# A change to a kernel

A Trainium2 kernel in Tile. Each change is traced through the code before it is run; then its result is given, and at the end why.

## The kernel

This version passes the check below.

~~~python
from contextlib import ExitStack
import concourse.bass as bass
import concourse.tile as tile
from concourse import mybir
from concourse.masks import make_identity
from concourse._compat import with_exitstack
F32 = mybir.dt.float32
AF = mybir.ActivationFunctionType
ALU = mybir.AluOpType
AX = mybir.AxisListType
PSUM = bass.MemoryType.PSUM
P = 128
H = 8
HF = 16
EPS = 1e-5
TINY = 1e-24
class InOrder:
    def __init__(self, tc, engine):
        self._tc, self._engine = tc, engine
    def __getattr__(self, name):
        method = getattr(self._engine, name)
        return lambda *args, **kw: self._tc.keep_in_program_order(method(*args, **kw))
@with_exitstack
def gated_block_kernel(
    ctx: ExitStack,
    tc: tile.TileContext,
    x: bass.AP,
    cx: bass.AP,
    g_xattn: bass.AP,
    g_ffn: bass.AP,
    ln_g: bass.AP,
    ln_b: bass.AP,
    w_in: bass.AP,
    wp_w1: bass.AP,
    wp_b1: bass.AP,
    wp_ln_g: bass.AP,
    wp_ln_b: bass.AP,
    wp_w2: bass.AP,
    wp_b2: bass.AP,
    w_out: bass.AP,
    b_out: bass.AP,
    Wq: bass.AP,
    Wk: bass.AP,
    Wv: bass.AP,
    Wo: bass.AP,
    Wff: bass.AP,
    out: bass.AP,
):
    nc = tc.nc
    B, S, D = x.shape
    M = cx.shape[1]
    NT = S // P
    NTOK = B * S
    NCTX = B * M
    GB = 4
    HD = H * P
    const = ctx.enter_context(tc.tile_pool(name="const", bufs=1))
    pa = ctx.enter_context(tc.tile_pool(name="pa", bufs=2))
    sw = ctx.enter_context(tc.tile_pool(name="sw", bufs=1))
    dram = ctx.enter_context(tc.tile_pool(name="dram", bufs=2, space=bass.MemoryType.DRAM))
    ps = ctx.enter_context(tc.tile_pool(name="ps", bufs=3, space=PSUM))
    ps_s = ctx.enter_context(tc.tile_pool(name="ps_s", bufs=2, space=PSUM))
    ps_z = ctx.enter_context(tc.tile_pool(name="ps_z", bufs=1, space=PSUM))
    pe, act, dve, pool = (
        InOrder(tc, e) for e in (nc.tensor, nc.scalar, nc.vector, nc.gpsimd)
    )
    x_v = x.rearrange("b (p t) d -> p b t d", t=NT)
    o_v = out.rearrange("b (p t) d -> p b t d", t=NT)
    c_v = cx.rearrange("b m d -> (b m) d")
    ident = const.tile([P, P], F32, name="ident")
    make_identity(nc, ident)
    ones = const.tile([P, P], F32, name="ones")
    dve.memset(ones, 1.0)
    nhalf = const.tile([P, 16], F32, name="nhalf")
    dve.memset(nhalf, -0.5)
    nquart = const.tile([P, H], F32, name="nquart")
    dve.memset(nquart, -0.25)
    phalf = const.tile([H, 1], F32, name="phalf")
    dve.memset(phalf, 0.5)
    gcol = const.tile([P, 2], F32, name="gcol")
    bcol = const.tile([P, 2], F32, name="bcol")
    with nc.allow_non_contiguous_dma(reason="256 values, once"):
        act.dma_start(out=gcol, in_=ln_g.rearrange("(c p) -> p c", p=P))
        act.dma_start(out=bcol, in_=ln_b.rearrange("(c p) -> p c", p=P))
    gates = const.tile([P, 2], F32, name="gates")
    act.dma_start(out=gates[:, 0:1], in_=g_xattn.partition_broadcast(P))
    act.dma_start(out=gates[:, 1:2], in_=g_ffn.partition_broadcast(P))
    winT = const.tile([P, 2, HD], F32, name="winT")
    woutT = const.tile([P, H, D], F32, name="woutT")
    ffw = {}
    for name in ("q", "k", "v"):
        ffw[name] = const.tile([P, 2, D], F32, name=f"w_{name}")
    w_of = const.tile([P, 2, 2 * D], F32, name="w_of")
    kT_all = const.tile([P, 2, NCTX], F32, name="kT_all")
    mv_x = const.tile([P, B * NT, 2], F32, name="mv_x")
    rstd_x = const.tile([P, B * NT], F32, name="rstd_x")
    nmr_x = const.tile([P, B * NT], F32, name="nmr_x")
    aw = const.tile([P, 2, H], F32, name="aw")
    tg = const.tile([P, 2], F32, name="tg")
    def rsqrt_of(r, v):
        rows, n = v.shape
        pool.tensor_tensor(r, v, nhalf[0:rows, 0:n], ALU.pow)
    def rsqrt(src, v, n, tag, rows=P, least=None):
        r = src.tile([rows, n], F32, tag=tag, name=tag)
        if least is None:
            pool.tensor_scalar(r, v, EPS, None, ALU.add)
        else:
            pool.tensor_scalar(r, v, least, None, ALU.max)
        rsqrt_of(r, r)
        return r
    def mm_tile():
        return ps.tile([P, 512], F32, tag="mm", name="mm")
    def head_stats(src, rows, n, tag):
        st = pa.tile([rows, n, 6], F32, tag=f"{tag}st", name=f"{tag}st")
        for i in range(n):
            dve.bn_stats(st[:, i, :], src(i))
        t = pa.tile([rows, 4, n], F32, tag=f"{tag}t", name=f"{tag}t")
        s, d, m2, n2 = (t[:, i, :] for i in range(4))
        dve.tensor_tensor(s, st[:, :, 1], st[:, :, 4], ALU.add)
        dve.tensor_tensor(d, st[:, :, 1], st[:, :, 4], ALU.subtract)
        dve.tensor_tensor(m2, st[:, :, 2], st[:, :, 5], ALU.add)
        dve.scalar_tensor_tensor(d, d, P / 4.0, d, ALU.mult, ALU.mult)
        dve.scalar_tensor_tensor(s, s, P / 4.0, s, ALU.mult, ALU.mult)
        dve.tensor_tensor(m2, m2, d, ALU.add)
        dve.tensor_tensor(n2, m2, s, ALU.add)
        dve.tensor_scalar(d, m2, P - 1.0, None, ALU.add)
        dve.reciprocal(d, d)
        return m2, n2, d
    def transpose_in(src):
        pt = mm_tile()
        for t in range(NT):
            for c in range(2):
                pe.transpose(
                    pt[:, c * S + t * P : c * S + (t + 1) * P],
                    src[:, t, c * P : (c + 1) * P],
                    ident,
                )
        return pt
    fvx = []
    nrx = const.tile([P, 4, 2 * H], F32, name="nrx")
    kept = [{} for _ in range(B)]
    given = set()
    def run(b, stage, *which):
        key = (b, stage.__name__, which)
        if key not in given:
            given.add(key)
            stage(b, *which)
    def load_x(b):
        xt = pa.tile([P, NT, D], F32, tag="x", name="x", bufs=8)
        nc.sync.dma_start(out=xt, in_=x_v[:, b])
        return xt
    def load_queries(b):
        kept[b]["x"] = load_x(b)
    def norm_inputs(b):
        xn = sw.tile([P, NT, D], F32, tag="wf_n", name="xn")
        for t in range(NT):
            i = b * NT + t
            pool.tensor_scalar(
                xn[:, t, :], kept[b]["x"][:, t, :], mv_x[:, i, 0:1], rstd_x[:, i : i + 1],
                ALU.subtract, ALU.mult,
            )
        kept[b]["xn"] = xn
    def transpose_inputs(b):
        k = kept[b]
        pt = transpose_in(k["xn"])
        xT = pa.tile([P, 2, S], F32, tag="xTc", name="xTc", bufs=1)
        for c in range(2):
            dve.tensor_scalar(
                xT[:, c, :], pt[:, c * S : (c + 1) * S], gcol[:, c : c + 1],
                bcol[:, c : c + 1], ALU.mult, ALU.add,
            )
        k["xTc"] = xT
    def halves_due(b):
        def least(b):
            return 2 * ((min(b, B - 1) * M + M - 1) // P + 1)
        return max(least(b), (least(b) + least(b + 1) + 1) // 2) if b >= 0 else 0
    def key_features(b):
        for half in range(halves_due(b - 1), halves_due(b)):
            i, hh = half // 2, half % 2
            rows = min(P, NCTX - i * P)
            if not fvx:
                for tag in ("wA", "wB"):
                    t = sw.tile([P, 2, HD], F32, tag=tag, name="fvx")
                    fvx.extend(t[:, j, :] for j in range(2))
            fv = fvx[i % 4][0:rows]
            pf = mm_tile()
            for c in range(2):
                pe.matmul(
                    pf[0:rows, :], lhsT=kT_all[:, c, i * P : i * P + rows],
                    rhs=winT[:, c, hh * 512 : (hh + 1) * 512],
                    start=(c == 0), stop=(c == 1),
                )
            act.copy(fv[:, hh * 512 : (hh + 1) * 512], pf[0:rows, :])
    def measure_keys(b):
        for i in range(halves_due(b - 1) // 2, halves_due(b) // 2):
            rows = min(P, NCTX - i * P)
            fv = fvx[i % 4][0:rows]
            nr = nrx[0:rows, i % 4, :]
            m2, n2, rt = head_stats(lambda h: fv[:, h * P : (h + 1) * P], rows, H, "k")
            pool.tensor_tensor(nr[:, 0:H], n2, nquart[0:rows], ALU.pow)
            dve.scalar_tensor_tensor(nr[:, H : 2 * H], m2, P - 1.0, rt, ALU.min, ALU.mult)
    def align_keys(b):
        k = kept[b]
        k["fv"] = sw.tile([P, 4, D], F32, tag="ct", name="fv", bufs=2).rearrange(
            "p a d -> p (a d)"
        )[0:M]
        k["nr"] = pa.tile([M, 2 * H], F32, tag="nr", name="nr")
        at = 0
        while at < M:
            i, row = divmod(b * M + at, P)
            n = min(P - row, M - at)
            nc.sync.dma_start(out=k["fv"][at : at + n], in_=fvx[i % 4][row : row + n])
            nc.sync.dma_start(out=k["nr"][at : at + n], in_=nrx[row : row + n, i % 4, :])
            at += n
    MA = 64
    MR = M - MA
    SL = MA + 32
    def weigh_keys(b):
        k = kept[b]
        k["dk"] = pa.tile([M, H // 2, 2, SL], F32, tag="dk", name="dk", bufs=1)
        pool.tensor_tensor(k["nr"], k["nr"], aw[0:M].rearrange("p w h -> p (w h)"), ALU.mult)
    def scale_keys(b):
        k = kept[b]
        dve.tensor_tensor(
            k["dk"],
            eyes.unsqueeze(1).to_broadcast([M, H // 2, 2, SL]),
            k["nr"][:, 0:H].rearrange("m (g i) -> m g i", i=2).unsqueeze(3).to_broadcast(
                [M, H // 2, 2, SL]
            ),
            ALU.mult,
        )
        for i in range(2):
            dve.tensor_copy(
                k["dk"][:, :, i, M + 16 * i], k["nr"][:, H + i : 2 * H : 2]
            )
    def transpose_keys(b, hh):
        k = kept[b]
        if hh == 0:
            k["fvT"] = pa.tile([P, H, SL], F32, tag="fvT", name="fvT", bufs=2)
        pt = mm_tile()
        for i in range(4):
            h = hh * 4 + i
            pe.matmul(
                pt[:, i * SL : (i + 1) * SL], lhsT=k["fv"][:, h * P : (h + 1) * P],
                rhs=k["dk"][:, h // 2, h % 2, :], start=True, stop=True,
            )
        out = k["fvT"][:, hh * 4 : hh * 4 + 4, :].rearrange("p h m -> p (h m)")
        (act.copy if hh == 0 else dve.tensor_copy)(out, pt[:, 0 : 4 * SL])
    def paired(pt, k, pair, rhs):
        for c in range(2):
            for i in range(2):
                h = 4 * pair + 2 * c + i
                pe.matmul(
                    pt[MA * i : MA * (i + 1), c * S : (c + 1) * S],
                    lhsT=k["fvT"][:, h, 0:MA], rhs=rhs(h), start=True, stop=True,
                )
    def key_outputs(b, pair):
        k = kept[b]
        if "vw" not in k:
            k["vw"] = pa.tile([P, 5, D], F32, tag="vw", name="vw", bufs=2)
        pg = mm_tile()
        if pair < 2:
            paired(pg, k, pair, lambda h: woutT[:, h, :])
            out = k["vw"][:, 2 * pair : 2 * pair + 2, :].rearrange("p g c -> p (g c)")
            (act.copy if pair == 0 else dve.tensor_copy)(out, pg)
            return
        for i in (1, 0):
            for j in range(4):
                n = 32 if i else MR + 1
                pe.matmul(
                    pg[32 * j : 32 * j + n, 0:D], lhsT=k["fvT"][:, 2 * j + i, MA : MA + n],
                    rhs=woutT[:, 2 * j + i, :], start=(i == 1), stop=(i == 0),
                )
        dve.tensor_tensor(k["vw"][:, 4, :], pg[:, 0:D], bias_t, ALU.add)
    def query_ratios(b):
        k = kept[b]
        k["s"] = pa.tile([P, 5, S], F32, tag="s", name="s", bufs=1)
        k["pr"] = mm_tile()
        for t in range(NT):
            pe.matmul(
                k["pr"][:, t * P : (t + 1) * P], lhsT=qrps[b % 2][t].rearrange("p h w -> p (h w)"),
                rhs=ident, start=(t == 0), stop=False,
            )
    def query_scores(b, pair):
        k = kept[b]
        if pair < 2:
            pg = mm_tile()
            paired(pg, k, pair, lambda h: k["fqT"][:, :, h, :])
            out = k["s"][:, 2 * pair : 2 * pair + 2, :].rearrange("p g q -> p (g q)")
            (act.copy if pair == 0 else dve.tensor_copy)(out, pg)
            return
        pg = k.pop("pr")
        for i in range(2):
            for j in range(4):
                n = MR + 16 * i
                pe.matmul(
                    pg[32 * j : 32 * j + n, 0:S], lhsT=k["fvT"][:, 2 * j + i, MA : MA + n],
                    rhs=k["fqT"][:, :, 2 * j + i, :], start=False, stop=(i == 1),
                )
        act.copy(k["s"][:, 4, :], pg[:, 0:S])
    def query_features(b, t, hh):
        k = kept[b]
        if hh == 0:
            k["fq", t] = pa.tile([P, HD], F32, tag="fq", name="fq", bufs=2)
        fq = k["fq", t]
        pf = mm_tile()
        for c in range(2):
            pe.matmul(
                pf, lhsT=k["xTc"][:, c, t * P : (t + 1) * P],
                rhs=winT[:, c, hh * 512 : (hh + 1) * 512],
                start=(c == 0), stop=(c == 1),
            )
        if hh == 0:
            act.copy(fq[:, 0:512], pf)
        else:
            dve.tensor_copy(fq[:, 512:1024], pf)
    def scale_queries(b, t):
        k = kept[b]
        fq = k["fq", t]
        m2, n2, rt = head_stats(lambda h: fq[:, h * P : (h + 1) * P], P, H, "q")
        rq = pa.tile([P, H], F32, tag="rq", name="rq")
        rsqrt_of(rq, n2)
        fq_h = fq.rearrange("p (h d) -> p h d", d=P)
        pool.tensor_tensor(
            fq_h, fq_h, rq.unsqueeze(2).to_broadcast([P, H, P]), ALU.mult
        )
        dve.scalar_tensor_tensor(
            qrps[b % 2][t][:, :, MR], m2, P - 1.0, rt, ALU.min, ALU.mult
        )
    def turn_queries(b, t):
        k = kept[b]
        if t == 0:
            k["fqT"] = pa.tile([P, S // 32, H, 32], F32, tag="fqT", name="fqT", bufs=1)
        if b < 2:
            for hh in range(2):
                pt = mm_tile()
                for i in range(4):
                    h = hh * 4 + i
                    pe.transpose(
                        pt[:, i * P : (i + 1) * P], k["fq", t][:, h * P : (h + 1) * P], ident
                    )
                (act.copy if hh == 0 else dve.tensor_copy)(
                    k["fqT"][:, 4 * t : 4 * t + 4, hh * 4 : hh * 4 + 4, :],
                    pt.rearrange("p (h i a) -> p i h a", h=4, a=32),
                )
            return
        fb = pa.tile([P, 4, H, 32], F32, tag="fb", name="fb", bufs=2)
        dve.transpose(
            fb.rearrange("p j h a -> p h j a"),
            k["fq", t].rearrange("p (h j a) -> p h j a", j=4, a=32),
        )
        fd = dram.tile([P, 4, H * 32], F32, tag="fd", name="fd")
        nc.sync.dma_start(out=fd, in_=fb.rearrange("p j h a -> p j (h a)"))
        for j in range(4):
            nc.sync.dma_start(
                out=k["fqT"][32 * j : 32 * j + 32, 4 * t : 4 * t + 4].rearrange(
                    "p i h a -> p i (h a)"
                ),
                in_=fd[:, j].rearrange("(i p) n -> p i n", p=32),
            )
    def attend(b, t):
        k = kept[b]
        po = mm_tile()
        for c in range(5):
            pe.matmul(
                po[:, 0:D], lhsT=k["s"][:, c, t * P : (t + 1) * P], rhs=k["vw"][:, c, :],
                start=(c == 0), stop=(c == 4),
            )
        dve.scalar_tensor_tensor(
            k["x"][:, t, :], po[:, 0:D], tg[:, 0:1], k["x"][:, t, :], ALU.mult, ALU.add
        )
    def ff_stats(b, t):
        k = kept[b]
        st = pa.tile([P, 6], F32, tag="st2", name="st2", bufs=4)
        mv = pa.tile([P, 2], F32, tag="mv2", name="mv2", bufs=4)
        dve.bn_stats(st, k["x"][:, t, :])
        dve.bn_aggr(mv, st)
        k["mv", t] = mv
        k["rs", t] = rsqrt(pa, mv[:, 1:2], 1, "rs2")
    def ff_norm(b, t):
        k = kept[b]
        if t == 0:
            k["xf"] = pa.tile([P, NT, D], F32, tag="xf", name="xf", bufs=1)
        dve.tensor_scalar(
            k["xf"][:, t, :], k["x"][:, t, :], k["mv", t][:, 0:1], k["rs", t][:, 0:1],
            ALU.subtract, ALU.mult,
        )
    def ff_transpose(b):
        k = kept[b]
        pt = transpose_in(k["xf"])
        xT = pa.tile([P, 2, S], F32, tag="xT", name="xT", bufs=1)
        act.copy(xT.rearrange("p c s -> p (c s)"), pt)
        k["xT"] = xT
    def ff_project(b, which):
        k = kept[b]
        xT = k["xT"]
        pp = mm_tile()
        for co in range(2):
            for c in range(2):
                pe.matmul(
                    pp[:, co * S : (co + 1) * S],
                    lhsT=ffw[which][:, c, co * P : (co + 1) * P],
                    rhs=xT[:, c, :],
                    start=(c == 0),
                    stop=(c == 1),
                )
        if which == "k":
            kT = pa.tile([P, 2, S], F32, tag="kTf", name="kTf", bufs=1)
            act.copy(kT.rearrange("p c s -> p (c s)"), pp)
            k["kTf"] = kT
        else:
            q2 = pa.tile([P, 2, 2, S], F32, tag="q2", name="q2", bufs=1)
            for i in range(2):
                act.mul(q2[:, i].rearrange("p c s -> p (c s)"), pp, par16[:, i : i + 1])
            k["q2"] = q2
    def ff_values(b):
        k = kept[b]
        pp = mm_tile()
        for t in range(NT):
            for c in range(2):
                pe.matmul(
                    pp[:, t * D : (t + 1) * D], lhsT=k["xT"][:, c, t * P : (t + 1) * P],
                    rhs=ffw["v"][:, c, :], start=(c == 0), stop=(c == 1),
                )
        v = pa.tile([P, NT, D], F32, tag="v", name="v", bufs=1)
        act.copy(v.rearrange("p t d -> p (t d)"), pp)
        k["v"] = v
    def scores(b, u):
        k = kept[b]
        g, kt = u // 2, u % 2
        sc = [ps_s.tile([P, 2, 2, S], F32, tag="sc", name="sc") for _ in range(2)]
        for j in range(4):
            rows = slice(32 * j, 32 * j + 32)
            pe.matmul(
                sc[j // 2][:, j % 2, :, :],
                lhsT=k["kTf"][rows, g, kt * P : (kt + 1) * P],
                rhs=k["q2"][rows, :, g, :],
                start=True,
                stop=True,
            )
        for jp in range(2):
            nm = pa.tile([P, 2, 2], F32, tag="nm", name="nm", bufs=4)
            dve.tensor_reduce(nm, sc[jp], AX.X, ALU.max, negate=True)
            k["sc", u, jp] = sc[jp], nm
        k["sums", u] = pa.tile([P, 4, 2], F32, tag="sums", name="sums")
    def exponents(b, u, jp):
        k = kept[b]
        sc, nm = k.pop(("sc", u, jp))
        e = pa.tile([P, 2, 2, S], F32, tag="e", name="e", bufs=5)
        for j in range(2):
            for i in range(2):
                act.activation(
                    e[:, j, i, :], sc[:, j, i, :], AF.Exp, bias=nm[:, j, i : i + 1],
                    accum_out=k["sums", u][:, 2 * jp + j, i : i + 1],
                )
        k["e", u, jp] = e
    def scale_values(b, u):
        k = kept[b]
        g, kt = u // 2, u % 2
        sums = k.pop(("sums", u))
        dve.reciprocal(sums, sums)
        dve.tensor_tensor(
            vzs[u % 2][:, :, 0:4:3, :],
            k["v"][:, kt, g * P : (g + 1) * P].rearrange("p (j i d) -> p j i d", i=2, d=16),
            sums.unsqueeze(3).to_broadcast([P, 4, 2, 16]),
            ALU.mult,
        )
    def mix_values(b, u):
        k = kept[b]
        g, kt = u // 2, u % 2
        if u == 0:
            k["zp"] = ps_z.tile([P, 2, S], F32, tag="zp", name="zp")
        es = [k.pop(("e", u, jp)) for jp in range(2)]
        for i in range(2):
            for j in range(4):
                pe.matmul(
                    k["zp"][32 * j : 32 * j + 32, g, :],
                    lhsT=vzs[u % 2][:, j, 2 * i : 2 * i + 2, :].rearrange("p i d -> p (i d)"),
                    rhs=es[j // 2][:, j % 2, i, :],
                    start=(i == 0 and kt == 0),
                    stop=(i == 1 and kt == NT - 1),
                )
        if u == 3:
            zT = pa.tile([P, 2, S], F32, tag="zT", name="zT", bufs=1)
            dve.tensor_copy(zT, k.pop("zp"))
            k["zT"] = zT
    def ff_out(b, t):
        k = kept[b]
        pu = mm_tile()
        for c in range(2):
            pe.matmul(
                pu, lhsT=k["zT"][:, c, t * P : (t + 1) * P], rhs=w_of[:, c, :],
                start=(c == 0), stop=(c == 1),
            )
        if t == 0:
            k["nn"] = pa.tile([P, 2, NT], F32, tag="nn", name="nn")
            k["u"] = pa.tile([P, NT, D], F32, tag="u", name="u")
        ge = pa.tile([P, D], F32, tag="ge", name="ge")
        act.activation(
            ge, pu[:, 0:D], AF.Square, accum_out=k["nn"][:, 0, t : t + 1]
        )
        dve.tensor_copy(k["u"][:, t, :], pu[:, D : 2 * D])
    def ff_norm_first(b):
        k = kept[b]
        k["i1"] = rsqrt(pa, k["nn"][:, 0, :], NT, "i1", least=TINY)
        for t in range(NT):
            ge = pa.tile([P, D], F32, tag="ge", name="ge")
            act.activation(
                ge, k["u"][:, t, :], AF.Square, scale=k["i1"][:, t : t + 1],
                accum_out=k["nn"][:, 1, t : t + 1],
            )
    def ff_norm_second(b):
        k = kept[b]
        i2 = rsqrt(pa, k["nn"][:, 1, :], NT, "i2", least=TINY)
        pool.tensor_tensor(i2, i2, k["i1"], ALU.mult)
        k["i2"] = i2
    def ff_gelu(b):
        k = kept[b]
        u, i2 = k["u"], k["i2"]
        for t in range(NT):
            act.activation(u[:, t, :], u[:, t, :], AF.Gelu, scale=i2[:, t : t + 1])
    def warm_exponentials(b):
        dry = pa.tile([1, 1], F32, tag="dry", name="dry")
        act.activation(dry, ones[0:1, 0:1], AF.Exp)
    def ff_add(b):
        u = kept[b]["u"]
        dve.scalar_tensor_tensor(kept[b]["x"], u, tg[:, 1:2], kept[b]["x"], ALU.mult, ALU.add)
        nc.sync.dma_start(out=o_v[:, b], in_=kept[b]["x"])
        kept[b] = None
    xs = {}
    NG = B // 2
    def load_group(g):
        for b in (2 * g, 2 * g + 1):
            xs[b] = load_x(b)
    w_in_n = sw.tile([P, H, D], F32, tag="wA", name="w_in_n")
    w_out_n = sw.tile([P, 2, HD], F32, tag="wB", name="w_out_n")
    def load_w_in(i):
        nc.sync.dma_start(
            out=w_in_n[:, 4 * i : 4 * i + 4, :],
            in_=w_in.rearrange("(h d) k -> d h k", d=P)[:, 4 * i : 4 * i + 4, :],
        )
    def load_w_out():
        nc.sync.dma_start(out=w_out_n, in_=w_out.rearrange("(c p) e -> p c e", p=P))
    wf_n = sw.tile([P, 2, D], F32, tag="wf_n", name="wf_n")
    def load_ff(*pairs):
        for w_t, w in pairs:
            nc.sync.dma_start(out=w_t, in_=w.rearrange("(c p) o -> p c o", p=P))
    cts = {}
    def load_ctx(g):
        ct = sw.tile([P, 4, D], F32, tag="ct", name="ct", bufs=2)
        n = min(4, NCTX // P - 4 * g)
        if n > 0:
            nc.sync.dma_start(
                out=ct[:, 0:n, :],
                in_=c_v[4 * g * P : (4 * g + n) * P].rearrange("(t p) d -> p t d", p=P),
            )
        if n < 4:
            nc.sync.dma_start(out=ct[0 : NCTX % P, n, :], in_=c_v[(4 * g + n) * P : NCTX])
        cts[g] = ct
    load_group(0)
    load_group(1)
    load_group(2)
    load_w_in(0)
    load_group(3)
    load_w_in(1)
    load_ctx(0)
    load_w_out()
    load_ctx(1)
    grow = sw.tile([P, D], F32, name="grow")
    nc.sync.dma_start(out=grow, in_=ln_g.partition_broadcast(P))
    w1_n = sw.tile([P, D], F32, name="w1_n")
    nc.sync.dma_start(out=w1_n, in_=wp_w1)
    w2_n = sw.tile([3, P], F32, name="w2_n")
    nc.sync.dma_start(out=w2_n, in_=wp_w2)
    b1_r = sw.tile([1, P], F32, name="b1_r")
    nc.sync.dma_start(out=b1_r, in_=wp_b1.unsqueeze(0))
    b2_r = sw.tile([1, 3], F32, name="b2_r")
    nc.sync.dma_start(out=b2_r, in_=wp_b2.unsqueeze(0))
    bo_n = sw.tile([1, D], F32, name="bo_n")
    nc.sync.dma_start(out=bo_n, in_=b_out.unsqueeze(0))
    wpg = sw.tile([H, P], F32, name="wpg")
    nc.sync.dma_start(out=wpg, in_=wp_ln_g.partition_broadcast(H))
    wpb = sw.tile([H, P], F32, name="wpb")
    nc.sync.dma_start(out=wpb, in_=wp_ln_b.partition_broadcast(H))
    xns = []
    for i in range(5):
        xn = sw.tile([P, D + 1], F32, name=f"xna{i}")
        pool.memset(xn[:, D : D + 1], 1.0)
        xns.append(xn)
    gram = ps_s.tile([P, 2, 2, S], F32, tag="sc", name="sc").rearrange("p c i s -> p c (i s)")
    def x_stats(g):
        for k in range(4 * g, 4 * g + 4):
            st = sw.tile([P, 6], F32, tag="st", name="st", bufs=4)
            dve.bn_stats(st, xs[k // NT][:, k % NT, :])
            dve.bn_aggr(mv_x[:, k, :], st)
    def x_scales(g):
        cols = slice(4 * g, 4 * g + 4)
        r = rstd_x[:, cols]
        pool.tensor_scalar(r, mv_x[:, cols, 1], 1.0 + EPS, EPS * EPS, ALU.mult, ALU.add)
        rsqrt_of(r, r)
        nm = nmr_x[:, cols]
        pool.tensor_scalar(nm, mv_x[:, cols, 0], -1.0, None, ALU.mult)
        pool.tensor_tensor(nm, nm, r, ALU.mult)
    def x_norm(k):
        act.activation(
            xns[k % 5][:, 0:D], xs[k // NT][:, k % NT, :], AF.Identity,
            bias=nmr_x[:, k : k + 1], scale=rstd_x[:, k : k + 1],
        )
    def x_gram(k):
        xn = xns[k % 5]
        for c in range(2):
            pe.matmul(
                gram[:, c, 0 : D + 1 - c * P],
                lhsT=xn[:, c * P : (c + 1) * P],
                rhs=xn[:, c * P : D + 1],
                start=(k == 0),
                stop=(k == B * NT - 1),
            )
    mvs = {}
    ksum = sw.tile([P, 2, 5], F32, name="ksum")
    def ctx_parts(g):
        return [(t, min(P, NCTX - (4 * g + t) * P)) for t in range(4) if (4 * g + t) * P < NCTX]
    def ctx_stats(g):
        ct = cts[g]
        mv = sw.tile([P, 4, 2], F32, tag="mvc", name="mvc", bufs=2)
        r = sw.tile([P, 4], F32, tag="rc", name="rc", bufs=2)
        parts = ctx_parts(g)
        if parts[-1][1] < P:
            dve.memset(mv, 1.0)
        for t, rows in parts:
            st = sw.tile([P, 6], F32, tag="st", name="st", bufs=4)
            dve.bn_stats(st[0:rows], ct[0:rows, t, :])
            dve.bn_aggr(mv[0:rows, t, :], st[0:rows])
        pool.tensor_scalar(r, mv[:, :, 1], EPS, None, ALU.add)
        rsqrt_of(r, r)
        mvs[g] = mv, r
    def ctx_norm(g):
        ct = cts[g]
        mv, r = mvs[g]
        for t, rows in ctx_parts(g):
            (dve if t < 2 else pool).tensor_scalar(
                ct[0:rows, t, :], ct[0:rows, t, :], mv[0:rows, t, 0:1], r[0:rows, t : t + 1],
                ALU.subtract, ALU.mult,
            )
    def ctx_transpose(g, c):
        pt = mm_tile()
        n = 0
        for t, rows in ctx_parts(g):
            pe.transpose(
                pt[:, t * P : t * P + rows], cts[g][0:rows, t, c * P : (c + 1) * P],
                ident[0:rows, 0:rows],
            )
            n += rows
        act.activation(
            kT_all[:, c, 4 * g * P : 4 * g * P + n], pt[:, 0:n], AF.Identity,
            bias=bcol[:, c : c + 1], scale=gcol[:, c : c + 1],
            accum_out=ksum[:, c, g : g + 1],
        )
    def transpose_w_in(c, hh):
        pt = mm_tile()
        for i in range(4):
            pe.transpose(
                pt[:, i * P : (i + 1) * P], w_in_n[:, hh * 4 + i, c * P : (c + 1) * P], ident
            )
        act.copy(winT[:, c, hh * 512 : (hh + 1) * 512], pt)
    def transpose_w_out(hp):
        pt = mm_tile()
        for i in range(4):
            h, c = hp * 2 + i // 2, i % 2
            pe.transpose(
                pt[:, i * P : (i + 1) * P], w_out_n[:, c, h * P : (h + 1) * P], ident
            )
        act.copy(woutT[:, hp * 2 : hp * 2 + 2, :].rearrange("p h c -> p (h c)"), pt)
    w1T = sw.tile([P, 2, P], F32, name="w1T")
    w2T = sw.tile([P, 3], F32, name="w2T")
    def transpose_predictor():
        pt = mm_tile()
        for c in range(2):
            pe.transpose(pt[:, c * P : (c + 1) * P], w1_n[:, c * P : (c + 1) * P], ident)
        pe.transpose(pt[:, 2 * P : 2 * P + 3], w2_n, ident[0:3, 0:3])
        act.copy(w1T.rearrange("p c o -> p (c o)"), pt[:, 0 : 2 * P])
        act.copy(w2T, pt[:, 2 * P : 2 * P + 3])
    woT = sw.tile([P, 2, D], F32, tag="gs", name="woT")
    def transpose_wo():
        pt = mm_tile()
        for c in range(2):
            for co in range(2):
                pe.transpose(
                    pt[:, c * D + co * P : c * D + (co + 1) * P],
                    w_of[:, co, c * P : (c + 1) * P],
                    ident,
                )
        act.copy(woT.rearrange("p c o -> p (c o)"), pt)
    def multiply_wo_wff():
        pt = mm_tile()
        for co in range(2):
            for c in range(2):
                pe.matmul(
                    pt[:, co * D : (co + 1) * D],
                    lhsT=woT[:, c, co * P : (co + 1) * P],
                    rhs=wf_n[:, c, :],
                    start=(c == 0),
                    stop=(c == 1),
                )
        dve.tensor_copy(w_of[:, :, D : 2 * D], pt.rearrange("p (c o) -> p c o", c=2))
    wcs = []
    def centre_w_in(c):
        if c == 0:
            wcs.append(sw.tile([P, 2, HD], F32, tag="wB", name="wc"))
        wm = sw.tile([P, H], F32, tag="wm", name="wm", bufs=2)
        winT_h = winT[:, c, :].rearrange("p (h d) -> p h d", d=P)
        dve.tensor_reduce(wm, winT_h, AX.X, ALU.add)
        dve.tensor_scalar(wm, wm, 1.0 / P, None, ALU.mult)
        pool.tensor_tensor(
            wcs[0][:, c, :].rearrange("p (h d) -> p h d", d=P),
            winT_h,
            wm.unsqueeze(2).to_broadcast([P, H, P]),
            ALU.subtract,
        )
    bias_t = const.tile([P, D], F32, name="bias_t")
    def gate():
        act.activation(tg, gates, AF.Tanh)
    def lay_out_bias():
        pt = mm_tile()
        pe.matmul(pt[0:32, 0:D], lhsT=sel, rhs=bo_n, start=True, stop=True)
        dve.tensor_copy(bias_t[0:32, :], pt[0:32, 0:D])
    par = const.tile([P, 2], F32, name="par")
    par16 = const.tile([P, 2], F32, name="par16")
    qrps, vzs = [], []
    for i in range(2):
        qrps.append([const.tile([P, H, 16], F32, name=f"qrp{i}{t}") for t in range(NT)])
        vzs.append(const.tile([P, 4, 4, 16], F32, name=f"vz{i}"))
    eyes = const.tile([M, 2, SL], F32, name="eyes")
    offd = sw.tile([P, P], F32, name="offd")
    sel = sw.tile([1, 32], F32, name="sel")
    def set_constants():
        dve.memset(sel, 0.0)
        dve.memset(sel[:, MR + 1 : MR + 2], 1.0)
        pool.memset(par[:, 0:1], 0.0)
        pool.memset(par[:, 1:2], 1.0)
        for j in range(4):
            pool.memset(par[32 * j : 32 * j + 16, 0:1], 1.0)
            pool.memset(par[32 * j : 32 * j + 16, 1:2], 0.0)
        pool.tensor_scalar(par16, par, 1.0 / 16.0, None, ALU.mult)
        for qrp in qrps[0] + qrps[1]:
            pool.memset(qrp, 0.0)
            pool.memset(qrp[:, 0, MR + 1 : MR + 2], 1.0)
        pool.memset(bias_t, 0.0)
        pool.memset(eyes, 0.0)
        for i in range(2):
            pool.tensor_copy(eyes[:, i, 0:MA], ident[0:M, 0:MA])
            pool.tensor_copy(
                eyes[:, i, MA + 16 * i : MA + 16 * i + MR], ident[0:M, MA:M]
            )
        for vz in vzs:
            pool.memset(vz, 0.0)
        dve.tensor_scalar(offd, ident, -1.0, 1.0, ALU.mult, ALU.add)
    set_constants()
    between = {
        1: [(transpose_w_in, 0, 0), (transpose_w_in, 1, 0), (load_ff, (w_of[:, :, 0:D], Wo))],
        2: [(ctx_stats, 0), (transpose_w_in, 0, 1), (transpose_w_in, 1, 1)],
        3: [(ctx_norm, 0), (transpose_w_out, 0), (transpose_w_out, 1)],
        4: [(ctx_stats, 1), (transpose_w_out, 2), (transpose_w_out, 3)],
        5: [(ctx_norm, 1), (ctx_transpose, 0, 0), (ctx_transpose, 0, 1), (load_ctx, 2)],
        6: [(centre_w_in, 0), (load_ff, (wf_n, Wff))],
        7: [(ctx_transpose, 1, 0), (ctx_transpose, 1, 1), (load_ctx, 3), (ctx_stats, 2)],
        8: [(ctx_norm, 2), (transpose_wo,)],
        9: [(ctx_stats, 3), (transpose_predictor,)],
        10: [(ctx_norm, 3), (ctx_transpose, 2, 0), (ctx_transpose, 2, 1), (load_ctx, 4)],
        11: [(centre_w_in, 1), (multiply_wo_wff,)],
        12: [
            (ctx_transpose, 3, 0), (ctx_transpose, 3, 1), (ctx_stats, 4),
            (load_ff, *((ffw[n], w) for n, w in zip("qkv", (Wq, Wk, Wv)))),
        ],
        13: [(ctx_norm, 4), (gate,)],
        14: [(ctx_transpose, 4, 0), (ctx_transpose, 4, 1), (lay_out_bias,)],
    }
    for g in range(-2, NG):
        if g + 2 < NG:
            x_stats(g + 2)
            x_scales(g + 2)
        if g == -1:
            for k in range(3):
                x_norm(k)
        if g < 0:
            continue
        extra = between.get(g, [])
        for i in range(4):
            k = 4 * g + i
            if k + 3 < B * NT:
                x_norm(k + 3)
            x_gram(k)
            if i < len(extra):
                stage, *which = extra[i]
                stage(*which)
        if g + 4 < NG:
            load_group(g + 4)
        elif g + 4 < NG + 2:
            for b in (2 * (g + 4 - NG), 2 * (g + 4 - NG) + 1):
                run(b, load_queries)
        if g == NG - 2:
            run(0, norm_inputs)
    wc = wcs[0]
    sums_x = sw.tile([P, 2], F32, name="sums_x")
    for c in range(2):
        dve.tensor_copy(sums_x[:, c : c + 1], gram[:, c, D - c * P : D - c * P + 1])
    lb = sw.tile([P, 2, 2], F32, name="lb")
    gx = sw.tile([P, 2], F32, name="gx")
    dve.tensor_tensor(gx, sums_x, gcol, ALU.mult)
    dve.scalar_tensor_tensor(lb[:, :, 0], bcol, NTOK / 2.0, gx, ALU.mult, ALU.add)
    dve.tensor_copy(lb[:, :, 1], bcol)
    bl = sw.tile([P, 2, 2], F32, name="bl")
    dve.tensor_copy(bl[:, :, 0], bcol)
    dve.tensor_copy(bl[:, :, 1], lb[:, :, 0])
    pt = mm_tile()
    for c in range(2):
        pe.transpose(pt[0:2, c * P : (c + 1) * P], lb[:, c, :], ident)
        pe.transpose(pt[0:2, D + c * P : D + (c + 1) * P], bl[:, c, :], ident)
    lbT = sw.tile([P, 2 * D], F32, tag="fc", name="lbT", bufs=2)[0:2]
    dve.tensor_copy(lbT, pt[0:2, :])
    gs = sw.tile([P, 2, D], F32, tag="gs", name="gs")
    for c in range(2):
        dve.scalar_tensor_tensor(
            gs[:, c, c * P : D], gram[:, c, 0 : D - c * P], gcol[:, c : c + 1],
            grow[:, c * P : D], ALU.mult, ALU.mult,
        )
    run(0, transpose_inputs)
    run(1, norm_inputs)
    pt = mm_tile()
    for c in range(2):
        pe.matmul(
            pt[:, c * D + c * P : (c + 1) * D], lhsT=lbT[:, c * P : (c + 1) * P],
            rhs=lbT[:, D + c * P : 2 * D], start=True, stop=True,
        )
    for c in range(2):
        dve.tensor_tensor(
            gs[:, c, c * P : D], gs[:, c, c * P : D], pt[:, c * D + c * P : (c + 1) * D], ALU.add
        )
    qk = sw.tile([P, 2, 2], F32, name="qk")
    dve.scalar_tensor_tensor(qk[:, :, 0], gx, 1.0 / NTOK, bcol, ALU.mult, ALU.add)
    dve.tensor_reduce(qk[:, :, 1], ksum, AX.X, ALU.add)
    dve.tensor_scalar(qk[:, :, 1], qk[:, :, 1], 1.0 / NCTX, None, ALU.mult)
    run(0, query_features, 0, 0)
    pt = mm_tile()
    pe.transpose(pt[:, 0:P], gs[:, 0, P:D], ident)
    act.copy(gs[:, 1, 0:P], pt[:, 0:P])
    pt = mm_tile()
    for h in range(H):
        for c in range(2):
            pe.matmul(
                pt[:, 2 * h : 2 * h + 2],
                lhsT=winT[:, c, h * P : (h + 1) * P],
                rhs=qk[:, c, :],
                start=(c == 0),
                stop=(c == 1),
            )
    feat = sw.tile([P, 2, H], F32, name="feat")
    dve.tensor_copy(feat, pt[:, 0 : 2 * H].rearrange("p (h w) -> p w h", w=2))
    y = sw.tile([P, 2, HD], F32, tag="wA", name="y")
    def correlate(co, hh):
        cs = slice(hh * 512, (hh + 1) * 512)
        pt = mm_tile()
        for c in range(2):
            pe.matmul(
                pt, lhsT=gs[:, c, co * P : (co + 1) * P], rhs=wc[:, c, cs],
                start=(c == 0), stop=(c == 1),
            )
        if co == 0:
            dve.tensor_copy(y[:, co, cs], pt)
        else:
            act.copy(y[:, co, cs], pt)
    correlate(0, 0)
    pt = mm_tile()
    for c in range(2):
        pe.matmul(
            pt[0:H, 0:P], lhsT=feat[:, c, :], rhs=w1T[:, c, :], start=(c == 0), stop=False
        )
    pe.matmul(pt[0:H, 0:P], lhsT=ones[0:1, 0:H], rhs=b1_r, start=False, stop=True)
    h1 = sw.tile([H, P], F32, name="h1")
    dve.tensor_copy(h1, pt[0:H, 0:P])
    sth = sw.tile([H, 6], F32, name="sth")
    mvh = sw.tile([H, 2], F32, name="mvh")
    dve.bn_stats(sth, h1)
    dve.bn_aggr(mvh, sth)
    rh = rsqrt(sw, mvh[:, 1:2], 1, "rh", rows=H)
    correlate(1, 0)
    correlate(0, 1)
    dve.tensor_scalar(h1, h1, mvh[:, 0:1], rh[:, 0:1], ALU.subtract, ALU.mult)
    dve.tensor_tensor(h1, h1, wpg, ALU.mult)
    dve.tensor_tensor(h1, h1, wpb, ALU.add)
    dve.tensor_scalar(h1, h1, 0.0, None, ALU.max)
    run(0, query_features, 0, 1)
    correlate(1, 1)
    pt = mm_tile()
    pe.transpose(pt[:, 0:H], h1, ident[0:H, 0:H])
    h1T = sw.tile([P, H], F32, name="h1T")
    dve.tensor_copy(h1T, pt[:, 0:H])
    fcs = sw.tile([P, H], F32, name="fcs")
    def square_up(hh):
        pt = mm_tile()
        for i in range(4):
            hs = slice((hh * 4 + i) * P, (hh * 4 + i + 1) * P)
            for c in range(2):
                pe.matmul(
                    pt[:, i * P : (i + 1) * P], lhsT=wc[:, c, hs], rhs=y[:, c, hs],
                    start=(c == 0), stop=(c == 1),
                )
        fc = sw.tile([P, 4, P], F32, tag="fc", name="fc", bufs=2)
        dve.scalar_tensor_tensor(
            fc,
            pt.rearrange("p (h d) -> p h d", d=P),
            1.0 / NTOK,
            offd.unsqueeze(1).to_broadcast([P, 4, P]),
            ALU.mult,
            ALU.mult,
        )
        for i in range(4):
            act.activation(
                fc[:, i, :], fc[:, i, :], AF.Square,
                accum_out=fcs[:, hh * 4 + i : hh * 4 + i + 1],
            )
    run(0, scale_queries, 0)
    square_up(0)
    run(0, query_features, 1, 0)
    pt = mm_tile()
    pe.matmul(pt[0:H, 0:3], lhsT=h1T, rhs=w2T, start=True, stop=False)
    pe.matmul(pt[0:H, 0:3], lhsT=ones[0:1, 0:H], rhs=b2_r, start=False, stop=True)
    lg = sw.tile([H, 3], F32, name="lg")
    dve.tensor_copy(lg, pt[0:H, 0:3])
    lm = sw.tile([H, 1], F32, name="lm")
    dve.tensor_reduce(lm, lg, AX.X, ALU.max, negate=True)
    square_up(1)
    lsum = sw.tile([H, 1], F32, name="lsum")
    act.activation(lg, lg, AF.Exp, bias=lm, accum_out=lsum)
    dve.reciprocal(lsum, lsum)
    dve.tensor_scalar(lg, lg, lsum[:, 0:1], None, ALU.mult)
    run(0, query_features, 1, 1)
    pt = mm_tile()
    pe.matmul(pt[0:H, 0:1], lhsT=fcs, rhs=ones[:, 0:1], start=True, stop=True)
    ds = sw.tile([H, 1], F32, name="ds")
    dve.tensor_copy(ds, pt[0:H, 0:1])
    pool.tensor_tensor(ds, ds, phalf, ALU.pow)
    act.activation(ds, ds, AF.Exp, scale=-5.0 / (P * P))
    run(1, transpose_inputs)
    run(0, key_features)
    run(0, measure_keys)
    run(0, align_keys)
    hw = sw.tile([H, 1], F32, name="hw")
    dve.scalar_tensor_tensor(hw, lg[:, 1:2], ds[:, 0:1], lg[:, 0:1], ALU.mult, ALU.add)
    pool.tensor_tensor(hw, hw, phalf, ALU.pow)
    dg = sw.tile([H, 2, H], F32, name="dg")
    dve.tensor_scalar(dg[:, 0, :], ident[0:H, 0:H], hw[:, 0:1], None, ALU.mult)
    dve.tensor_scalar(dg[:, 1, :], ident[0:H, 0:H], lg[:, 2:3], 4.0, ALU.mult, ALU.mult)
    run(0, turn_queries, 0)
    pt = mm_tile()
    pe.matmul(
        pt[:, 0 : 2 * H], lhsT=ones[0:H, :], rhs=dg.rearrange("p w h -> p (w h)"),
        start=True, stop=True,
    )
    dve.tensor_copy(aw.rearrange("p w h -> p (w h)"), pt[:, 0 : 2 * H])
    run(0, weigh_keys)
    run(0, scale_keys)
    run(0, scale_queries, 1)
    run(1, query_features, 0, 0)
    run(0, transpose_keys, 0)
    run(0, transpose_keys, 1)
    run(1, query_features, 0, 1)
    for pair in (2, 0, 1):
        run(0, key_outputs, pair)
    run(1, key_features)
    run(0, turn_queries, 1)
    run(0, query_ratios)
    for pair in range(3):
        run(0, query_scores, pair)
    run(1, measure_keys)
    run(1, align_keys)
    run(0, attend, 0)
    run(0, ff_stats, 0)
    run(0, ff_norm, 0)
    run(1, query_features, 1, 0)
    run(0, attend, 1)
    run(0, ff_stats, 1)
    run(0, ff_norm, 1)
    run(1, query_features, 1, 1)
    run(1, weigh_keys)
    run(1, scale_keys)
    run(1, scale_queries, 0)
    run(1, scale_queries, 1)
    run(0, ff_transpose)
    run(0, ff_project, "k")
    run(0, ff_project, "q")
    run(0, ff_values)
    cycle = [
        (4, load_queries),
        (-1, mix_values, 3),
        (0, scores, 0),
        (2, transpose_inputs),
        (0, exponents, 0, 0),
        (-1, ff_out, 0),
        (-1, ff_out, 1),
        (0, exponents, 0, 1),
        (2, query_features, 0, 0),
        (0, scale_values, 0),
        (2, query_features, 0, 1),
        (1, query_ratios),
        (-1, ff_norm_first),
        (-1, ff_norm_second),
        (0, scores, 1),
        (1, query_scores, 0),
        (0, exponents, 1, 0),
        (1, query_scores, 1),
        (1, query_scores, 2),
        (0, exponents, 1, 1),
        (0, mix_values, 0),
        (2, weigh_keys),
        (2, scale_queries, 0),
        (2, query_features, 1, 0),
        (0, scale_values, 1),
        (2, query_features, 1, 1),
        (0, scores, 2),
        (0, exponents, 2, 0),
        (0, mix_values, 1),
        (2, turn_queries, 0),
        (1, attend, 0),
        (1, ff_stats, 0),
        (2, scale_keys),
        (1, attend, 1),
        (0, exponents, 2, 1),
        (-1, ff_gelu),
        (2, warm_exponentials),
        (1, ff_norm, 0),
        (1, ff_stats, 1),
        (0, scale_values, 2),
        (3, key_features),
        (1, ff_norm, 1),
        (2, scale_queries, 1),
        (2, transpose_keys, 0),
        (2, transpose_keys, 1),
        (1, ff_transpose),
        (0, scores, 3),
        (0, mix_values, 2),
        (2, key_outputs, 2),
        (2, key_outputs, 0),
        (2, key_outputs, 1),
        (3, norm_inputs),
        (2, turn_queries, 1),
        (3, measure_keys),
        (3, align_keys),
        (0, exponents, 3, 0),
        (1, ff_project, "k"),
        (0, exponents, 3, 1),
        (1, ff_project, "q"),
        (1, ff_values),
        (0, scale_values, 3),
        (-1, ff_add),
    ]
    for n in range(-4, B + 1):
        for ahead, stage, *which in cycle:
            if 0 <= n + ahead < B:
                run(n + ahead, stage, *which)
_INS = [
    "x", "ctx_1024", "g_xattn", "g_ffn",
    "L0_xattn_ln_g", "L0_xattn_ln_b", "L0_xattn_w_in",
    "L0_xattn_wp_w1", "L0_xattn_wp_b1", "L0_xattn_wp_ln_g", "L0_xattn_wp_ln_b",
    "L0_xattn_wp_w2", "L0_xattn_wp_b2", "L0_xattn_w_out", "L0_xattn_b_out",
    "L0_ffn_Wq", "L0_ffn_Wk", "L0_ffn_Wv", "L0_ffn_Wo", "L0_ffn_Wff",
]
_OUTS = [((32, 256, 256), "float32")]
def kernel(**inputs):
    import numpy as _np
    import concourse.bacc as _bacc
    import concourse.tile as _tile
    from concourse import mybir as _mybir
    from concourse.bass_utils import run_bass_kernel_spmd as _run
    nc = _bacc.Bacc("TRN2", target_bir_lowering=False, num_devices=1)
    arrays, args = {}, []
    for name in _INS:
        a = _np.ascontiguousarray(inputs[name])
        arrays[f"in_{name}_dram"] = a
        args.append(nc.dram_tensor(f"in_{name}_dram", a.shape, _mybir.dt.from_np(a.dtype), kind="ExternalInput").ap())
    for i, (shape, dtype) in enumerate(_OUTS):
        dt = _mybir.dt.from_np(_np.dtype(dtype))
        args.append(nc.dram_tensor(f"out_{i}_dram", shape, dt, kind="ExternalOutput").ap())
    with _tile.TileContext(nc) as tc:
        gated_block_kernel(tc, *args)
    r = _run(nc, [arrays], core_ids=[0])
    got = tuple(r.results[0][f"out_{i}_dram"] for i in range(len(_OUTS)))
    return got[0]
~~~

## The check

Each version is built for the chip and then run in the instruction-level simulator with its race detector on. The run must end, and the outputs must be finite and agree with the reference within bounds. A version can fail by a data race, a semaphore race, a deadlock, NaN or inf, wrong values, a read of memory that it has not written, or a refusal by the build. The simulator fills memory that was never written with NaN and refuses most reads of bytes that still belong to an earlier tile. Tile gives a tile its slot at its first write; tiles of one tag take their slots in the order in which the code first writes them, while other ready work may be reordered; a deadlock over slots is found when the kernel is built.

## Change 1, to the kernel above

~~~diff
--- before.py
+++ after.py
@@ -559,42 +559,40 @@
         cts[g] = ct
     load_group(0)
     load_group(1)
+    load_w_in(0)
     load_group(2)
-    load_w_in(0)
+    load_w_in(1)
     load_group(3)
-    load_w_in(1)
     load_ctx(0)
-    load_w_out()
-    load_ctx(1)
     grow = sw.tile([P, D], F32, name="grow")
-    nc.sync.dma_start(out=grow, in_=ln_g.partition_broadcast(P))
+    act.dma_start(out=grow, in_=ln_g.partition_broadcast(P))
     w1_n = sw.tile([P, D], F32, name="w1_n")
-    nc.sync.dma_start(out=w1_n, in_=wp_w1)
+    act.dma_start(out=w1_n, in_=wp_w1)
     w2_n = sw.tile([3, P], F32, name="w2_n")
-    nc.sync.dma_start(out=w2_n, in_=wp_w2)
+    act.dma_start(out=w2_n, in_=wp_w2)
     b1_r = sw.tile([1, P], F32, name="b1_r")
-    nc.sync.dma_start(out=b1_r, in_=wp_b1.unsqueeze(0))
+    act.dma_start(out=b1_r, in_=wp_b1.unsqueeze(0))
     b2_r = sw.tile([1, 3], F32, name="b2_r")
-    nc.sync.dma_start(out=b2_r, in_=wp_b2.unsqueeze(0))
+    act.dma_start(out=b2_r, in_=wp_b2.unsqueeze(0))
     bo_n = sw.tile([1, D], F32, name="bo_n")
-    nc.sync.dma_start(out=bo_n, in_=b_out.unsqueeze(0))
+    act.dma_start(out=bo_n, in_=b_out.unsqueeze(0))
     wpg = sw.tile([H, P], F32, name="wpg")
-    nc.sync.dma_start(out=wpg, in_=wp_ln_g.partition_broadcast(H))
+    act.dma_start(out=wpg, in_=wp_ln_g.partition_broadcast(H))
     wpb = sw.tile([H, P], F32, name="wpb")
-    nc.sync.dma_start(out=wpb, in_=wp_ln_b.partition_broadcast(H))
+    act.dma_start(out=wpb, in_=wp_ln_b.partition_broadcast(H))
     xns = []
     for i in range(5):
         xn = sw.tile([P, D + 1], F32, name=f"xna{i}")
         pool.memset(xn[:, D : D + 1], 1.0)
         xns.append(xn)
     gram = ps_s.tile([P, 2, 2, S], F32, tag="sc", name="sc").rearrange("p c i s -> p c (i s)")
-    def x_stats(g):
-        for k in range(4 * g, 4 * g + 4):
+    def x_stats(first, last):
+        for k in range(first, last):
             st = sw.tile([P, 6], F32, tag="st", name="st", bufs=4)
             dve.bn_stats(st, xs[k // NT][:, k % NT, :])
             dve.bn_aggr(mv_x[:, k, :], st)
-    def x_scales(g):
-        cols = slice(4 * g, 4 * g + 4)
+    def x_scales(first, last):
+        cols = slice(first, last)
         r = rstd_x[:, cols]
         pool.tensor_scalar(r, mv_x[:, cols, 1], 1.0 + EPS, EPS * EPS, ALU.mult, ALU.add)
         rsqrt_of(r, r)
@@ -633,14 +631,17 @@
             dve.bn_aggr(mv[0:rows, t, :], st[0:rows])
         pool.tensor_scalar(r, mv[:, :, 1], EPS, None, ALU.add)
         rsqrt_of(r, r)
-        mvs[g] = mv, r
+        nm = sw.tile([P, 4], F32, tag="nmc", name="nmc", bufs=2)
+        pool.tensor_scalar(nm, mv[:, :, 0], -1.0, None, ALU.mult)
+        pool.tensor_tensor(nm, nm, r, ALU.mult)
+        mvs[g] = nm, r
     def ctx_norm(g):
         ct = cts[g]
-        mv, r = mvs[g]
+        nm, r = mvs[g]
         for t, rows in ctx_parts(g):
-            (dve if t < 2 else pool).tensor_scalar(
-                ct[0:rows, t, :], ct[0:rows, t, :], mv[0:rows, t, 0:1], r[0:rows, t : t + 1],
-                ALU.subtract, ALU.mult,
+            act.activation(
+                ct[0:rows, t, :], ct[0:rows, t, :], AF.Identity,
+                bias=nm[0:rows, t : t + 1], scale=r[0:rows, t : t + 1],
             )
     def ctx_transpose(g, c):
         pt = mm_tile()
@@ -757,47 +758,47 @@
         dve.tensor_scalar(offd, ident, -1.0, 1.0, ALU.mult, ALU.add)
     set_constants()
     between = {
-        1: [(transpose_w_in, 0, 0), (transpose_w_in, 1, 0), (load_ff, (w_of[:, :, 0:D], Wo))],
-        2: [(ctx_stats, 0), (transpose_w_in, 0, 1), (transpose_w_in, 1, 1)],
-        3: [(ctx_norm, 0), (transpose_w_out, 0), (transpose_w_out, 1)],
-        4: [(ctx_stats, 1), (transpose_w_out, 2), (transpose_w_out, 3)],
-        5: [(ctx_norm, 1), (ctx_transpose, 0, 0), (ctx_transpose, 0, 1), (load_ctx, 2)],
-        6: [(centre_w_in, 0), (load_ff, (wf_n, Wff))],
-        7: [(ctx_transpose, 1, 0), (ctx_transpose, 1, 1), (load_ctx, 3), (ctx_stats, 2)],
+        1: [(transpose_w_in, 0, 0), (transpose_w_in, 1, 0), (ctx_stats, 0)],
+        2: [(transpose_w_in, 0, 1), (transpose_w_in, 1, 1), (load_w_out,)],
+        3: [(ctx_norm, 0), (load_ctx, 1)],
+        4: [(ctx_transpose, 0, 0), (ctx_transpose, 0, 1), (load_ff, (w_of[:, :, 0:D], Wo))],
+        5: [(transpose_w_out, 0), (transpose_w_out, 1), (ctx_stats, 1), (load_ctx, 2)],
+        6: [(transpose_w_out, 2), (transpose_w_out, 3), (ctx_norm, 1), (load_ff, (wf_n, Wff))],
+        7: [(ctx_transpose, 1, 0), (ctx_transpose, 1, 1), (ctx_stats, 2), (load_ctx, 3), (centre_w_in, 0)],
         8: [(ctx_norm, 2), (transpose_wo,)],
-        9: [(ctx_stats, 3), (transpose_predictor,)],
-        10: [(ctx_norm, 3), (ctx_transpose, 2, 0), (ctx_transpose, 2, 1), (load_ctx, 4)],
-        11: [(centre_w_in, 1), (multiply_wo_wff,)],
-        12: [
-            (ctx_transpose, 3, 0), (ctx_transpose, 3, 1), (ctx_stats, 4),
+        9: [(ctx_transpose, 2, 0), (ctx_transpose, 2, 1), (ctx_stats, 3), (load_ctx, 4)],
+        10: [
+            (ctx_norm, 3), (transpose_predictor,), (centre_w_in, 1),
             (load_ff, *((ffw[n], w) for n, w in zip("qkv", (Wq, Wk, Wv)))),
         ],
-        13: [(ctx_norm, 4), (gate,)],
-        14: [(ctx_transpose, 4, 0), (ctx_transpose, 4, 1), (lay_out_bias,)],
+        11: [(ctx_transpose, 3, 0), (ctx_transpose, 3, 1), (ctx_stats, 4)],
+        12: [(ctx_norm, 4), (multiply_wo_wff,)],
+        13: [(ctx_transpose, 4, 0), (ctx_transpose, 4, 1), (gate,)],
+        14: [(lay_out_bias,)],
     }
-    for g in range(-2, NG):
+    for first in (0, 2, 4):
+        last = min(first + 2, 4) if first < 4 else 8
+        x_stats(first, last)
+        x_scales(first, last)
+    for k in range(3):
+        x_norm(k)
+    for g in range(NG):
         if g + 2 < NG:
-            x_stats(g + 2)
-            x_scales(g + 2)
-        if g == -1:
-            for k in range(3):
-                x_norm(k)
-        if g < 0:
-            continue
+            x_stats(4 * g + 8, 4 * g + 12)
+            x_scales(4 * g + 8, 4 * g + 12)
         extra = between.get(g, [])
         for i in range(4):
             k = 4 * g + i
             if k + 3 < B * NT:
                 x_norm(k + 3)
             x_gram(k)
-            if i < len(extra):
-                stage, *which = extra[i]
+            if i == 1 and g + 4 < NG:
+                load_group(g + 4)
+            elif i == 1 and g + 4 < NG + 2:
+                for b in (2 * (g + 4 - NG), 2 * (g + 4 - NG) + 1):
+                    run(b, load_queries)
+            for stage, *which in extra[i : i + 1] if i < 3 else extra[3:]:
                 stage(*which)
-        if g + 4 < NG:
-            load_group(g + 4)
-        elif g + 4 < NG + 2:
-            for b in (2 * (g + 4 - NG), 2 * (g + 4 - NG) + 1):
-                run(b, load_queries)
         if g == NG - 2:
             run(0, norm_inputs)
     wc = wcs[0]
~~~

### Trace

1. The hunks in order.
 - The opening loads are reordered. `load_w_in(0)` and `load_w_in(1)` move earlier, `load_w_out()` and `load_ctx(1)` leave the opening, and eight small loads (`grow` to `wpb`) move from `nc.sync` to `act`.
 - `x_stats` and `x_scales` take a range `first, last` of `mv_x`, `rstd_x` and `nmr_x` columns.
 - `ctx_stats` adds `nm` (tag "nmc", [P,4], bufs=2), and `mvs[g]` holds `nm, r`. `ctx_norm` moves from DVE and Pool to `act.activation` with bias and scale.
 - `between` is rearranged: tags "wA", "wB", "ct", "gs", "wf_n" and "mm" are touched.
 - The driver loop gets a new prologue, calls `load_group(g + 4)` at `i == 1`, and at `i == 3` runs `extra[3:]`.

2. Opening loads. Does any consumer lose its writer? `w_in_n` still gets both halves before `transpose_w_in` at g=1. The eight small tiles each have a tag of their own in `sw`, so their writes wait for no slot. `act.dma_start` through `InOrder` is the form `gcol` uses. These DMAs precede every activation on that queue and take their data only from DRAM inputs, so an ordered ACT stream cannot deadlock behind them. The Trainium skill's DMA engine page says a DMA's data has landed only at the full semaphore count; Tile emits that wait at each reader. None of the loads casts or accumulates, so an ACT issue is legal.

3. Statistics ranges. x is [32,256,256], so NT=2, NG=16, with 64 tiles. For `first in (0, 2, 4)`, `last = min(first + 2, 4) if first < 4 else 8` gives (0,2), (2,4), (4,8). In the loop, g=0 gives (8,12), g=6 gives (32,36), and g=13 gives (60,64); g=14 and g=15 are skipped by `g + 2 < NG`. All 64 columns are covered once. Is any column read early? `x_norm(k+3)` at g=0, i=3 reads column 6, written in the prologue; at g=1, i=1 it reads column 8, written when g=0 began. At the end, k+3=63 at k=60 was written at g=13. No gap.

4. The earlier `load_group`. Tag "x" has 8 slots, two batches per group, so group g+4 takes the slots of group g. Are all reads of group g traced first? Its `x_stats` ran at g-2 or in the prologue. Its last read is `x_norm(4g+3)`, issued at i=0 because k+3 = 4g+3. The load comes at i=1, after `x_norm(4g+4)`, which reads group g+1. Thus g=0: tile 3 is normalised at i=0, then batches 8 and 9 load. At g=11, batches 30 and 31 load; at g=12, i=1, `load_queries` 0 and 1 take the slots of group 12, whose last `x_norm(51)` was at k=48. g=13 loads 2 and 3. The first-write order of the tag remains groups 0 to 15, then queries 0 to 3, and `run(0, norm_inputs)` at g=14 finds its tile loaded.

5. The slice `extra[i : i + 1] if i < 3 else extra[3:]`. Python takes the whole conditional as the iterable. For g=7 with five entries, i=0,1,2 run one each and i=3 runs `load_ctx 3` and `centre_w_in 0`. For g=14, only i=0 has work. Every entry runs once.

6. Tag "ct", bufs=2. Tile 0 loads first, tile 1 at g=3. `load_ctx 2` at g=5 needs tile 0 released: `ctx_transpose 0,0` and `0,1` were at g=4, i=0 and 1. `load_ctx 3` at g=7, i=3 needs tile 1: its transposes ran at g=7, i=0 and 1. `load_ctx 4` at g=9, i=3 needs tile 2: transposed at g=9, i=0 and 1. Does each statistic follow its load? stats 0 at g=1, stats 1 at g=5 (load g=3), stats 2 at g=7 (g=5), stats 3 at g=9 (g=7), stats 4 at g=11 (g=9). Norms follow at 3, 6, 8, 10, 12 and transposes at 4, 7, 9, 11, 13. No slot demand precedes its release, so a slot cycle does not arise here.

7. Tags "mvc", "rc" and "nmc" have two slots. Norm 0 at g=3 precedes stats 2 at g=7; norm 1 at g=6 precedes stats 3 at g=9; norm 2 at g=8 precedes stats 4 at g=11. All readers are traced before reuse.

8. Values of the new norm. `nm` = -mean·r, and ACT computes `func(scale * in + bias)` = r·x - mean·r, equal to the removed (x - mean)·r up to rounding. Is `mv[:, :, 0]` fully written? `dve.memset(mv, 1.0)` runs when the last part is short; otherwise the same four columns serve `r`, which already reads `mv[:, :, 1]` whole. `parts` for group 4 covers fewer than four tiles, so the question rests on a short last part. M is not printed; `load_ctx` takes its remainder branch there with `NCTX % P` rows, which must be nonzero for that DMA to make sense. The memset then fills column 0 as well as column 1, so no NaN enters `nm`.

9. Operand legality. `nm` and `r` are SBUF fp32 [rows,1] pointer operands from partition 0, the form `x_norm` uses. `ct` is rewritten in place over identical addresses, and the ScalarE page lists no restriction on that. The two new Pool instructions keep their partitions, all in SBUF; the second reads `nm` from the first on the same Q7 core's partitions, and Tile orders them anyway.

10. Weight chains. `load_w_out` at g=2 writes the "wB" tile; `transpose_w_out` runs at g=5 and 6; `wc` takes the slot in `centre_w_in 0` at g=7. `centre_w_in 1` at g=10 reads `winT` finished at g=2. `Wo` loads at g=4, `transpose_wo` reads it at g=8. `Wff` loads at g=6, i=3, and `multiply_wo_wff` reads it with `woT` at g=12, before `xn` takes "wf_n" at g=14 and `gs` takes "gs" after the loop. `transpose_predictor` at g=10 and `lay_out_bias` at g=14 read tiles loaded at the start. `ffw` loads at g=10, first read in `ff_project`.

11. Ordered engines. Could ACT block PE in a cycle? `x_norm(k+3)` overwrites `xns[(k+3)%5]`, last read by `x_gram(k-2)`, issued earlier. `ctx_norm` on ACT waits only for earlier DVE and Pool work. Each "mm" tile is drained inside the stage that writes it.

12. Space. "nmc" adds 2 × 32 = 64 bytes a partition. A sum from the printed shapes, at M=79 (the largest that `M + 16 * i` within SL=96 allows), gives const about 55,424, pa 110,784 and sw 46,400 bytes, 212,608 in all. With 64 more it is 212,672 against about 208 KiB. A smaller M leaves more room. It fits, narrowly at the extreme.

13. Weighing. No step found a fault. The riskiest new access is the earlier `load_group(g + 4)` into slots of group g, closed by `x_norm(k + 3)` at i=0, which is the group's last read. Next is the tight SBUF total. The forecast is that the version would pass.

Verdict before the run: it passes the check (chance of passing: 92 in 100).

### Result

The version passed the check.

## Why change 1 passed

A near version deadlocked:

~~~text
DeadlockException: Deadlock detected!
Tile wc_402 (needed by I-406, InstTensorTensor from kernel.py::22) is waiting for a slot of tag 'wB' of pool 'sw' (bufs=1); all of that tag's slots are held by w_out_n_109.
Tile ct_648 (needed by I-649, InstDMACopy from kernel.py::553) is waiting for a slot of tag 'ct' (without tag= or offset=, a tile's tag is its name) of pool 'sw' (bufs=2); all of that tag's slots are held by ct_421, ct_534.
Tile x_564 (needed by I-565, InstDMACopy from kernel.py::150) is waiting for a slot of tag 'x' (without tag= or offset=, a tile's tag is its name) of pool 'pa' (bufs=8); all of that tag's slots are held by x_366, x_368, x_410, x_412, x_454, x_456, x_499, x_501.
[cut]
~~~

From that version to this one:

~~~diff
--- before.py
+++ after.py
@@ -761,13 +761,13 @@
         1: [(transpose_w_in, 0, 0), (transpose_w_in, 1, 0), (ctx_stats, 0)],
         2: [(transpose_w_in, 0, 1), (transpose_w_in, 1, 1), (load_w_out,)],
-        3: [(centre_w_in, 0), (ctx_norm, 0), (load_ctx, 1)],
+        3: [(ctx_norm, 0), (load_ctx, 1)],
         4: [(ctx_transpose, 0, 0), (ctx_transpose, 0, 1), (load_ff, (w_of[:, :, 0:D], Wo))],
         5: [(transpose_w_out, 0), (transpose_w_out, 1), (ctx_stats, 1), (load_ctx, 2)],
         6: [(transpose_w_out, 2), (transpose_w_out, 3), (ctx_norm, 1), (load_ff, (wf_n, Wff))],
-        7: [(ctx_transpose, 1, 0), (ctx_transpose, 1, 1), (ctx_stats, 2), (load_ctx, 3)],
-        8: [(centre_w_in, 1), (ctx_norm, 2), (transpose_wo,)],
+        7: [(ctx_transpose, 1, 0), (ctx_transpose, 1, 1), (ctx_stats, 2), (load_ctx, 3), (centre_w_in, 0)],
+        8: [(ctx_norm, 2), (transpose_wo,)],
         9: [(ctx_transpose, 2, 0), (ctx_transpose, 2, 1), (ctx_stats, 3), (load_ctx, 4)],
         10: [
-            (ctx_norm, 3), (transpose_predictor,),
+            (ctx_norm, 3), (transpose_predictor,), (centre_w_in, 1),
             (load_ff, *((ffw[n], w) for n, w in zip("qkv", (Wq, Wk, Wv)))),
         ],
@@ -798,6 +798,5 @@
                 for b in (2 * (g + 4 - NG), 2 * (g + 4 - NG) + 1):
                     run(b, load_queries)
-            if i < len(extra):
-                stage, *which = extra[i]
+            for stage, *which in extra[i : i + 1] if i < 3 else extra[3:]:
                 stage(*which)
         if g == NG - 2:
~~~

The place most easily broken is the single "wB" slot. `w_out_n` takes it at `load_w_out` (g=2); `wc` needs it at its first write, the Pool `tensor_tensor` in `centre_w_in` 0. In this version the last reads, `transpose_w_out` 2 and 3, stand at g=6, and `(centre_w_in, 0)` at g=7. The changed loop, `extra[i : i + 1] if i < 3 else extra[3:]`, is what reaches that fifth entry.

The near version had `(centre_w_in, 0)` at g=3. Its message names the pair: `wc_402`, needed by I-406, waits while `w_out_n_109` holds "wB".

From the code, the likely ring is this. Pool keeps program order, so `x_scales(24, 28)`, traced at the start of g=4, queues behind that `tensor_tensor`. `x_norm(24)` needs those scales and `x_gram(24)` needs `x_norm(24)`. PE keeps program order too, so `transpose_w_out` 2 and 3 at g=6 stay behind it and `w_out_n` is never released. The "ct" and "x" waits are likely consequences.

The deciding rule, from the check's text and the message: a slot is taken at first write, and readers of the old tile must not be queued behind that write.

On a chip. No chip run of this version is shown, and a pass in the simulator leaves that open.

The trace in hindsight. The forecast was right. Step 10 decided it: `transpose_w_out` at g=5 and 6, then `centre_w_in 0` at g=7. Step 6 closed "ct" and step 4 closed "x".

Step 11 is false twice. "Each "mm" tile is drained inside the stage that writes it": `query_ratios` keeps `k["pr"]` until `query_scores` pair 2. "waits only for earlier DVE and Pool work": `ctx_norm` also depends on the `load_ctx` DMA into `ct`. Neither changes the outcome.

Step 8 guesses, since M is not printed: "fewer than four tiles" could be three full tiles plus a short fourth. Step 12's totals recount correctly for its assumed M=79; the pass settles that the build fits.

To carry over. When moving stages that share a one-slot tag between in-order engines, check that neither the old tile's last reader, nor any work ahead of that reader on its own engine, nor any work feeding either, is queued behind the new tile's first write.
